# Routing-rank accumulation moved to spare columns of the Q/O PSUM tile, with the tensor and vector slot order rearranged around it

A Trainium2 kernel in raw Bass, reviewed for correctness before it was run.

## The reference

~~~python
import numpy as np
import jax
import jax.numpy as jnp
def _softmax(x, axis=-1):
    return jax.nn.softmax(x, axis=axis)
def _gelu(x):
    return jax.nn.gelu(x, approximate=True)
def _silu(x):
    return jax.nn.silu(x)
def _sigmoid(x):
    return jax.nn.sigmoid(x)
def _layernorm(x, axis=-1, eps=1e-05):
    m = jnp.mean(x, axis=axis, keepdims=True)
    v = jnp.var(x, axis=axis, keepdims=True)
    return (x - m) / jnp.sqrt(v + eps)
def _scatter_add(tgt, idx, src, axis=0):
    return tgt.at[idx].add(src)
def _segment_sum(src, seg, n):
    return jax.ops.segment_sum(src, seg, n)
kernel_name = 'mk_flamingo_gated_d1_seqx_r4_c4e83a'
def setup_inputs(seed: int=0):
    np.random.seed(seed)
    _w = jnp.asarray
    def _rec_inputs():
        import jax
        import jax.numpy as jnp
        _rk = jax.random.key(seed)
        x = 7.22e-05 + 1 * jax.random.normal(jax.random.fold_in(_rk, 1), (8, 512, 256), jnp.float32)
        _lenS = 512 - jax.random.randint(jax.random.fold_in(_rk, 7), (8,), 0, max(1, 512 // 4) + 1, jnp.int32)
        _lenS2 = 512 - jax.random.randint(jax.random.fold_in(_rk, 8), (8,), 0, max(1, 512 // 4) + 1, jnp.int32)
        _ctx_1024P = jax.random.normal(jax.random.fold_in(_rk, 11), (8, 16, 256), jnp.float32)
        _ctx_1024c = jax.random.dirichlet(jax.random.fold_in(_rk, 511), 0.3 * jnp.ones((16,), jnp.float32), (8, 512))
        _ctx_1024t = jnp.einsum('bsk,bkd->bsd', _ctx_1024c, _ctx_1024P)
        _ctx_1024t = _ctx_1024t * jax.lax.rsqrt(jnp.mean(jnp.square(_ctx_1024t)) + 1e-12) * 0.953939
        ctx_1024 = 4.13588e-05 + 0.999923 * (_ctx_1024t + 0.3 * jax.random.normal(jax.random.fold_in(_rk, 611), (8, 512, 256), jnp.float32))
        _g = jax.random.normal(jax.random.fold_in(_rk, 9001), (2, 1), jnp.float32)
        _g = jnp.sign(_g) * jnp.maximum(jnp.abs(_g), 1.0) + (_g == 0) * 1.0
        g_xattn = _g[0]
        g_ffn = _g[1]
        return (x, ctx_1024, g_xattn, g_ffn)
    x, ctx_1024, g_xattn, g_ffn = _rec_inputs()
    def _L0_xattn_setup():
        import jax, jax.numpy as jnp
        import numpy as np
        D_EMB = 256
        N_HEADS = 16
        D_K = D_EMB // N_HEADS
        B, L = (4, 512)
        key = jax.random.key(seed)
        kx, kc, kq, kk, kv, ko = jax.random.split(key, 6)
        bound = float(np.sqrt(3.0 / D_EMB))
        uni = lambda k: jax.random.uniform(k, (D_EMB, D_EMB), jnp.float32, -bound, bound)
        return {'x': jax.random.normal(kx, (B, L, D_EMB), jnp.float32), 'context': jax.random.normal(kc, (B, L, D_EMB), jnp.float32), 'Wq': uni(kq), 'Wk': uni(kk), 'Wv': uni(kv), 'Wo': uni(ko)}
    _L0_xattn_all = _L0_xattn_setup()
    _L0_xattn_in = {k: v for k, v in _L0_xattn_all.items() if k in ('Wq', 'Wk', 'Wv', 'Wo')}
    del _L0_xattn_all
    def _L0_ffn_setup():
        import jax, jax.numpy as jnp
        import numpy as np
        H = 256
        I = 256
        E = 8
        key = jax.random.key(seed)
        ks = jax.random.split(key, 8)
        s = 0.02
        x = jax.random.normal(ks[0], (4, 512, H), dtype=jnp.float32)
        Wg = jax.random.normal(ks[1], (H, E), dtype=jnp.float32) * s
        bg = jnp.zeros((E,), dtype=jnp.float32)
        W1 = jax.random.normal(ks[2], (E, H, I), dtype=jnp.float32) * s
        b1 = jnp.zeros((E, I), dtype=jnp.float32)
        W2 = jax.random.normal(ks[3], (E, I, H), dtype=jnp.float32) * s
        b2 = jnp.zeros((E, H), dtype=jnp.float32)
        return {'x': x, 'Wg': Wg, 'bg': bg, 'W1': W1, 'b1': b1, 'W2': W2, 'b2': b2}
    _L0_ffn_all = _L0_ffn_setup()
    _L0_ffn_in = {k: v for k, v in _L0_ffn_all.items() if k in ('Wg', 'bg', 'W1', 'b1', 'W2', 'b2')}
    del _L0_ffn_all
    return {'x': x, 'ctx_1024': ctx_1024, 'g_xattn': g_xattn, 'g_ffn': g_ffn, 'L0_xattn_Wq': _L0_xattn_in['Wq'], 'L0_xattn_Wk': _L0_xattn_in['Wk'], 'L0_xattn_Wv': _L0_xattn_in['Wv'], 'L0_xattn_Wo': _L0_xattn_in['Wo'], 'L0_ffn_Wg': _L0_ffn_in['Wg'], 'L0_ffn_bg': _L0_ffn_in['bg'], 'L0_ffn_W1': _L0_ffn_in['W1'], 'L0_ffn_b1': _L0_ffn_in['b1'], 'L0_ffn_W2': _L0_ffn_in['W2'], 'L0_ffn_b2': _L0_ffn_in['b2']}
def reference(x, ctx_1024, g_xattn, g_ffn, L0_xattn_Wq, L0_xattn_Wk, L0_xattn_Wv, L0_xattn_Wo, L0_ffn_Wg, L0_ffn_bg, L0_ffn_W1, L0_ffn_b1, L0_ffn_W2, L0_ffn_b2):
    import jax
    import jax.numpy as jnp
    def _L0_xattn_ref(x, context, Wq, Wk, Wv, Wo):
        import jax, jax.numpy as jnp
        import numpy as np
        D_EMB = 256
        N_HEADS = 16
        D_K = D_EMB // N_HEADS
        B, L = (4, 512)
        b, length, d = x.shape
        Q = (x @ Wq.T).reshape(b, length, N_HEADS, D_K).swapaxes(-2, -1)
        K = (context @ Wk.T).reshape(b, length, N_HEADS, D_K).swapaxes(-2, -1)
        V = (context @ Wv.T).reshape(b, length, N_HEADS, D_K).swapaxes(-2, -1)
        qk = jnp.einsum('blih,bljh->blij', Q, K) / jnp.sqrt(jnp.asarray(D_K, x.dtype))
        attn = jax.nn.softmax(qk, axis=-1)
        valued = jnp.einsum('blij,bljh->blih', attn, V)
        concat = valued.swapaxes(-2, -1).reshape(b, length, d)
        return concat @ Wo.T
    def _L0_ffn_ref(x, Wg, bg, W1, b1, W2, b2):
        import jax, jax.numpy as jnp
        import numpy as np
        H = 256
        I = 256
        E = 8
        B, S, Hd = x.shape
        xf = x.reshape(-1, Hd)
        logits = xf @ Wg + bg
        gates = jax.nn.softmax(logits, axis=-1)
        idx = jnp.argmax(gates, axis=-1)
        h = jax.nn.gelu(jnp.einsum('th,ehi->tei', xf, W1) + b1, approximate=False)
        y = jnp.einsum('tei,eih->teh', h, W2) + b2
        out = jnp.take_along_axis(y, idx[:, None, None], axis=1)[:, 0, :]
        return out.reshape(B, S, Hd)
    x = x + jnp.tanh(g_xattn[0]) * _L0_xattn_ref(_layernorm(x, axis=-1), ctx_1024, L0_xattn_Wq, L0_xattn_Wk, L0_xattn_Wv, L0_xattn_Wo)
    x = x + jnp.tanh(g_ffn[0]) * _L0_ffn_ref(_layernorm(x, axis=-1), L0_ffn_Wg, L0_ffn_bg, L0_ffn_W1, L0_ffn_b1, L0_ffn_W2, L0_ffn_b2)
    return x
_drawn_inputs = setup_inputs
def setup_inputs(seed=0):
    import zlib
    import numpy as np
    out = dict(_drawn_inputs(seed))
    spreads = {'L0_ffn_bg': (0.0, 0.1), 'L0_ffn_b1': (0.0, 0.493), 'L0_ffn_b2': (0.0, 0.1)}
    factors = {}
    for name, (base, spread) in spreads.items():
        noise = np.random.default_rng([zlib.crc32(name.encode()), seed]).standard_normal(out[name].shape)
        drawn = base * np.exp(spread * noise) if base else spread * noise
        out[name] = jnp.asarray(drawn.astype(out[name].dtype))
    for name, factor in factors.items():
        out[name] = (out[name] * factor).astype(out[name].dtype)
    return out
~~~

## The kernel before

This version passed the check below.

Parts that the change does not touch are left out, as marked.

~~~python
from contextlib import ExitStack
import concourse.bass as bass
from concourse import mybir
ALU = mybir.AluOpType
ACT = mybir.ActivationFunctionType
AX = mybir.AxisListType
F32 = mybir.dt.float32
BF16 = mybir.dt.bfloat16
I32 = mybir.dt.int32
U32 = mybir.dt.uint32
P = 128
D = 256
KC = D // P
H = 16
EPS = 1e-5
T8 = 8
E = 8
DE = D + E
RING = 8
OUT = 4
EARLY = 2 * RING
SPREAD = 16 * T8
WARM = 7
LATE = 16 * (E // 2) * 3
W1 = KC * D + KC
W1_RING = 4
MEAN, RSTD, TOK = D + E, D + E + 1, D + E + 2
ROW = D + E + 4
C_ID, C_TRI, C_REV, C_BASE, C_TRI8 = 0, P, 2 * P, 2 * P + 8, 2 * P + 16
C_TOK = C_TRI8 + 64
C_NUM = C_TOK + 32
C_BLK = C_NUM + E * 32
C_END = C_BLK + 2
def wait(eng, sem, value):
    if isinstance(value, int) and value <= 0:
        return
    eng.wait_ge(sem, value)
def wait_apart(eng, sem, value, passed):
    if isinstance(value, int) and value <= 0:
        return
    eng.wait_ge(sem, value)
    eng.sem_inc(passed, 1)
class Steps:
    def __init__(self, eng, sem, call, per_call):
        self.eng, self.sem, self.base, self.per, self.at = eng, sem, call * per_call, per_call, 0
    def then(self, ins, passed=None):
        ins.then_inc(self.sem, 1)
        self.at += 1
        assert self.at <= self.per
        if passed is None:
            self.eng.wait_ge(self.sem, self.base + self.at)
        else:
            wait_apart(self.eng, self.sem, self.base + self.at, passed)
def flamingo_block(nc, x, x_t, ctx_t, g_x, g_f, w_kv, w_qg, w_o, wo_t, bg, w1b, w2, b2, consts, out):
    tokens = x.shape[0]
    tiles = tokens // P
    pairs = tiles // 2
    region = P + tokens
    blocks = tiles + E - 1
    last_pair = pairs - 1
    last_batch = pairs // 2 - 1
    early_tiles = 2 * (last_pair - 3)
    assert EARLY * P <= early_tiles * P - E * (P - 1)
    x_v = x.rearrange("(p j) d -> p j d", p=P)
    rows = nc.dram_tensor("routed_rows", (E * region, ROW), F32).ap()
    with ExitStack() as stack:
        def sb(name, shape, dt=F32):
            return stack.enter_context(nc.sbuf_tensor("sb_" + name, shape, dt))
        def ps(name, shape):
            return stack.enter_context(nc.psum_tensor("ps_" + name, shape, F32))
        def sem(name):
            return stack.enter_context(nc.semaphore(name))
# ... lines 73 to 142 left out
        tab = sb("tab", [P, 2, 64], I32)
        w1_all = sb("w1_all", [P, E, W1])
        w1_sb = [kb[0][:].rearrange("p t f -> p (t f)")[:, W1 * i:W1 * (i + 1)] for i in range(W1_RING)]
        spare = wkv[:].rearrange("p v k c -> p (v k c)")
        xb = [sb(f"xb_{i}", [P, ROW])[:] for i in range(RING - 3)] + [spare[:, ROW * i:ROW * (i + 1)] for i in range(3)]
        xbn = [ct[0][:, i].rearrange("p s t -> p (s t)") for i in range(2)]
        xbt = [ct[1][:, i] for i in range(2)]
        ht = [sb(f"ht_{i}", [P, KC, P]) for i in range(2)]
        yo = [sb(f"yo_{i}", [P, D]) for i in range(2)]
        yf = [y_k[0][:, D * i:D * (i + 1)] for i in range(2)] + [q_n[:, i, :] for i in range(2)]
        tok_i = [sb(f"tok_i_{i}", [P, 1], U32) for i in range(OUT)]
        so = ps("so", [P, 512])
        av = ps("av", [P, 512])
        tr = ps("tr", [P, 512])
        to = ps("to", [P, 512])
        pr = ps("pr", [P, 1024])
        qo = ps("qo", [P, 1024])
        x_t_ps = [pr[:, 512 * i:512 * i + D] for i in range(2)]
        h_ps = [so[:, 0:D], tr[:, 0:D]]
        y_ps = [av[:, 0:D], to[:, 0:D]]
        lap_ps = qo[:, 960:992]
        def rows_of(j):
            return xs[j // 2][:, 2 * (j % 2):2 * (j % 2) + 2, :]
        def row_numbers(m):
            first = 4 if isinstance(m, int) and m == last_batch else 0
            return pos_i[:, first:first + 4]
        def rank_ps(m, first, end):
            bank = qo[:, 448:512] if isinstance(m, int) and m == last_batch else av
            return bank[:, first:end]
        cst_in, gate_in, late_in = sem("cst_in"), sem("gate_in"), sem("late_in")
        wkv_in, wq_in, wo_in = [sem(f"wkv_in{v}") for v in range(2)], sem("wq_in"), sem("wo_in")
        x_in = [sem(f"x_in{i}") for i in range(2)]
        xt_in = [sem(f"xt_in{i}") for i in range(2)]
        ct_in = [sem(f"ct_in{i}") for i in range(2)]
        kb_in = [sem(f"kb_in{i}") for i in range(2)]
        vb_in = [sem(f"vb_in{i}") for i in range(2)]
        kb_clear = [sem(f"kb_clear{i}") for i in range(2)]
        vb_clear = [sem(f"vb_clear{i}") for i in range(2)]
        const_step, consts_ok, zero_ok = sem("const_step"), sem("consts_ok"), sem("zero_ok")
        tanh_ok, mean_done, wqg_ok = sem("tanh_ok"), sem("mean_done"), sem("wqg_ok")
        wog_done, wog_ok = sem("wog_done"), sem("wog_ok")
        passed_dve, passed_pool = sem("passed_dve"), sem("passed_pool")
        ln_step, ln_var, ln_pow, qn_done = sem("ln_step"), sem("ln_var"), sem("ln_pow"), sem("qn_done")
        q_done, kv_done, k0_done = sem("q_done"), sem("kv_done"), sem("k0_done")
        yq_out, yk_out, yv_out = sem("yq_out"), sem("yk_out"), sem("yv_out")
        score_done = sem("score_done")
        max_done, sub_done, exp_done = sem("max_done"), sem("sub_done"), sem("exp_done")
        at_done, at_out = sem("at_done"), sem("at_out")
        sum_done, inv_done, rt_done = sem("sum_done"), sem("inv_done"), sem("rt_done")
        av_done = sem("av_done")
        om_done = sem("om_done")
        cn_done, ot_done, ot_out, wo_done = sem("cn_done"), sem("ot_done"), sem("ot_out"), sem("wo_done")
        res_step, res_var, res_pow = sem("res_step"), sem("res_var"), sem("res_pow")
        pick_step, oh_done, rank_done = sem("pick_step"), sem("oh_done"), sem("rank_done")
        pos_step, rank_read, pos_done = sem("pos_step"), sem("rank_read"), sem("pos_done")
        routed = sem("routed")
        pad_in = sem("pad_in")
# ... lines 200 to 209 left out
        block = stack.enter_context(nc.Block())
        def slots(eng, pre, slot, end=None, first=2, last=2, step=2):
            pre()
            for k in range(first):
                slot(k, k % step, k // 2)
            with eng.Fori(0, (pairs - first - last) // step) as turn:
                for k in range(first, first + step):
                    slot(step * turn + k, k % step, step // 2 * turn + k // 2)
            for k in range(pairs - last, pairs - 2 if end else pairs):
                slot(k, k % step, k // 2)
            if end:
                end()
        def has(k, shift):
            return not isinstance(k, int) or 0 <= k + shift < pairs
        def block_slots(eng, slot, skew, first=EARLY):
            with eng.Fori(first // RING, blocks // RING) as turn:
# ... lines 226 to 229 left out
        def divide(eng, n):
            eng.wait_ge(om_done, n + 1)
            eng.wait_ge(rt_done, n + 1)
            wait(eng, ot_done, n)
# ... lines 234 to 241 left out
        def load_ct(eng, n, i):
            wait(eng, kv_done, n - 1 if not isinstance(n, int) or n > 1 else 0)
            eng.dma_start(ct[i][:].rearrange("p a b c -> p (a b c)"),
                          ctx_t[bass.ds(n, 1)].rearrange("a p f -> p (a f)")).then_inc(ct_in[i], 16)
        def load_xt(eng, n, i):
            wait(eng, q_done, n - 1 if not isinstance(n, int) or n > 1 else 0)
            eng.dma_start(xt[i][:].rearrange("p a b c -> p (a b c)"),
                          x_t[bass.ds(n, 1)].rearrange("a p f -> p (a f)")).then_inc(xt_in[i], 16)
# ... lines 250 to 253 left out
        def spread_v(eng, n, i, blocks_of):
            wait(eng, av_done, n - 1 if not isinstance(n, int) or n > 1 else 0)
            eng.wait_ge(yv_out, n + 1)
            for t in blocks_of:
# ... lines 258 to 260 left out
        def _(sp):
# ... lines 262 to 291 left out
            with sp.Fori(1, E // 2 + 1) as turn:
# ... lines 293 to 295 left out
                slot(2 * turn + 1, 1)
            for k in range(E + 2, pairs - 2):
                late_w1(2 * (k - E - 2))
                spread_k(sp, k + 2, k % 2, range(T8))
                spread_v(sp, k + 2, k % 2, range(0, T8, 2) if k + 2 == last_pair else range(T8))
            def fetch(b, q, turn):
                row = sp.value_load(tab[0:1, 0, bass.ds(b, 1)], min_val=0, max_val=(E - 1) * region + tokens)
# ... lines 303 to 308 left out
            sp.wait_ge(tab_done, 2)
            sp.wait_ge(routed, 32 * pairs)
            sp.wait_ge(pad_in, 16 * E // 2)
            block_slots(sp, fetch, 0)
# ... lines 313 to 315 left out
        def _(pe):
# ... lines 317 to 334 left out
                    last.then_inc(done, 1)
            def project_q(n, i):
                wait(pe, qn_done, n)
                wait(pe, res_step, 3 * (n - 3) + 1 if not isinstance(n, int) or n > 2 else 0)
                project_264(xt[i], wqg_c, qo, q_done)
            def project_q_last():
                pe.wait_ge(xt_in[1], 16 * (pairs // 2))
                pe.wait_ge(yk_out, pairs)
                pe.wait_ge(yv_out, pairs)
                project_264(xt[1], wqg_c, pr, q_done)
            def scores(n, i):
                pe.wait_ge(yq_out, n + 1)
                wait(pe, sub_done, n)
                for r in range(4):
                    for u in range(2):
                        for q in range(4):
                            b = 16 * u + 4 * q + r
                            last = pe.matmul(so[32 * q:32 * q + 32, r * P:(r + 1) * P],
                                             lhsT=y_q[:, 4 * q + r, u:u + 2, :].rearrange("p a b -> p (a b)"),
                                             rhs=kb[i][:, :, H * b:H * b + H], start=(u == 0), stop=(u == 1))
                last.then_inc(score_done, 1)
            def transpose_a(n):
                pe.wait_ge(exp_done, n + 1)
                wait(pe, at_out, n)
                for r in range(4):
                    last = pe.transpose(tr[:, r * P:(r + 1) * P], pe_x[:, r * P:(r + 1) * P], ident)
                last.then_inc(at_done, 1)
            def values(n, i, batch):
                pe.wait_ge(at_out, n + 1)
                wait(pe, om_done, n)
                if batch is not None:
                    pe.wait_ge(rank_read, 2 * batch + 2)
                for r in range(4):
                    for u in range(2):
                        for q in range(4):
                            b = 16 * u + 4 * q + r
                            last = pe.matmul(av[32 * q:32 * q + 32, r * P:(r + 1) * P],
                                             lhsT=at[:, 4 * r + q, u:u + 2, :].rearrange("p a b -> p (a b)"),
                                             rhs=vb[i][:, :, H * b:H * b + H], start=(u == 0), stop=(u == 1))
                last.then_inc(av_done, 1)
            def transpose_o(n):
                pe.wait_ge(cn_done, n + 1)
                wait(pe, ot_out, n)
                if isinstance(n, int) and n == 0:
                    pe.wait_ge(wog_ok, 1)
                for kc in range(KC):
                    for u in range(2):
                        q = (kc * 2 + u) * P
                        last = pe.transpose(to[:, q:q + P],
                                            cn[:, u, 8 * kc:8 * kc + 8, :].rearrange("p h i -> p (h i)"), ident)
                last.then_inc(ot_done, 1)
            def project_o(n):
                pe.wait_ge(ot_out, n + 1)
                pe.wait_ge(qn_done, n + 3)
                if isinstance(n, int) and n == 0:
                    pe.wait_ge(wog_ok, 1)
                project_264(ot, wog, qo, wo_done)
            def project_o_13(s):
                if s == 0:
                    pe.wait_ge(ot_out, last_pair - 1)
                    pe.wait_ge(res_step, 3 * (last_pair - 3) + 1)
                project_264(ot, wog, qo, wo_done, (s,))
            def project_o_14(s):
                if s == 0:
                    pe.wait_ge(ot_out, last_pair)
                    pe.wait_ge(qn_done, pairs)
                project_264(ot_14, wog, pr, wo_done, (s,))
            def project_o_15(s):
                if s == 0:
                    pe.wait_ge(ot_out, pairs)
                    pe.wait_ge(res_step, 3 * (last_pair - 2) + 1)
                project_264(ot, wog, qo, wo_done, (s,))
            def ranks(m):
                pe.wait_ge(oh_done, m + 1)
                if not isinstance(m, int) or m < last_batch:
                    pe.wait_ge(om_done, 2 * m + 3 if not isinstance(m, int) or m < last_batch - 1 else pairs)
                pe.matmul(rank_ps(m, 0, 5 * E), lhsT=tri[:], rhs=oh_b[:].rearrange("p s e -> p (s e)"), start=True, stop=False)
                for s in range(4):
                    last = pe.matmul(rank_ps(m, (s + 1) * E, 5 * E), lhsT=ones[:],
                                     rhs=oh_b[:, s].unsqueeze(1).broadcast_to([P, 4 - s, E]), start=False, stop=(s == 3))
                last.then_inc(rank_done, 1)
            def slot(k, q, t):
                pe.wait_ge(*landed(kb_in, q, t, 0, SPREAD))
                scores(k, q)
                if has(k, 2):
                    pe.wait_ge(*landed(ct_in, q, t, 2, 16))
                    pe.wait_ge(yk_out, k + 2)
                    pe.wait_ge(yv_out, k + 2)
                    project_kv(k + 2, q, 0)
                if has(k, -1):
                    transpose_o(k - 1)
                if has(k, 1):
                    pe.wait_ge(*landed(xt_in, q, t, 1, 16))
                    project_q(k + 1, 1 - q)
                transpose_a(k)
                batch = t - 1 if q == 1 and has(k, -3) else None
                if batch is not None:
                    ranks(batch)
                if has(k, 2):
                    project_kv(k + 2, q, 1)
                if has(k, -1):
                    project_o(k - 1)
                if isinstance(k, int) and k == 0:
                    wo_gates()
                pe.wait_ge(*landed(vb_in, q, t, 0, SPREAD))
                values(k, q, batch)
            def wo_gates():
                pe.wait_ge(wo_in, 32)
                for hc in range(KC):
                    for kc in range(KC):
                        last = pe.matmul(to[:, hc * E:(hc + 1) * E], lhsT=wo_sb[:, kc, hc * P:(hc + 1) * P],
                                         rhs=wqg_c[:, kc, D:DE], start=(kc == 0), stop=(kc == KC - 1))
                last.then_inc(wog_done, 1)
            def warm():
                pe.wait_ge(const_step, 1)
                for _ in range(WARM):
                    pe.matmul(av[:, 0:P], lhsT=mean_w[:], rhs=mean_w[:], start=True, stop=True)
            def pre():
                warm()
                pe.wait_ge(ct_in[0], 16)
                pe.wait_ge(wkv_in[0], 16)
                for s in range(2):
                    project_first(0, s)
                pe.wait_ge(wq_in, 16)
                for kc in range(KC):
                    last = pe.matmul(qo[:, 0:DE], lhsT=mean_w[:], rhs=wqg[:, kc, :], start=(kc == 0), stop=(kc == KC - 1))
                last.then_inc(mean_done, 1)
                pe.wait_ge(wkv_in[1], 16)
                project_first(1, 0)
                pe.wait_ge(wqg_ok, 1)
                pe.wait_ge(xt_in[0], 16)
                project_q(0, 0)
                project_first(1, 1)
                pe.wait_ge(ct_in[1], 16)
                pe.wait_ge(yk_out, 1)
                project_kv(1, 1, 0)
                pe.wait_ge(yv_out, 1)
                project_kv(1, 1, 1)
                pe.wait_ge(cst_in, 16)
                pe.wait_ge(zero_ok, 1)
            def end():
                n = last_pair - 1
                pe.wait_ge(kb_in[0], SPREAD * (pairs // 2))
                scores(n, 0)
                project_q_last()
                transpose_o(n - 1)
                transpose_a(n)
                project_o_13(0)
                pe.wait_ge(vb_in[0], SPREAD * (pairs // 2))
                values(n, 0, None)
                pe.wait_ge(kb_in[1], SPREAD * (pairs // 2))
                scores(n + 1, 1)
                transpose_o(n)
                project_o_13(1)
                project_o_14(0)
                transpose_a(n + 1)
                project_o_14(1)
                pe.wait_ge(vb_in[1], SPREAD * (pairs // 2))
                values(n + 1, 1, None)
                pe.wait_ge(late_in, LATE)
                pe.wait_ge(tab_done, 1)
                transpose_b(0, 0)
                transpose_b(1, 1)
                layer1(0, 0, 0)
                transpose_o(n + 1)
                layer1(1, 1, 0)
                transpose_b(2, 0)
                project_o_15(0)
                ranks(last_batch - 1)
                project_o_15(1)
                layer2(0, 0)
                transpose_b(3, 1)
            def transpose_b(b, i):
                pe.wait_ge(xbn_done, b + 1)
                wait(pe, xbt_out, b - 1)
                if isinstance(b, int) and b == 0:
                    pe.wait_ge(res_step, 3 * (last_pair - 1) + 1)
                for kc in range(KC):
                    last = pe.transpose(x_t_ps[i][:, kc * P:(kc + 1) * P], xbn[i][:, kc * P:(kc + 1) * P], ident)
                last.then_inc(xbt_done, 1)
            def layer1(b, q, turn):
                i = q % 2
                pe.wait_ge(xbt_out, b + 1)
                pe.wait_ge(w1_done, b + 1)
                wait(pe, gelu_done, b - 1)
                for ic in range(KC):
# ... lines 521 to 525 left out
            def layer2(b, i):
                ex = pe.value_load(tab[0:1, 1, bass.ds(b, 1)], min_val=0, max_val=E - 1)
                pe.wait_ge(gelu_done, b + 1)
                wait(pe, yb_done, b - 1)
                if isinstance(b, int) and b == 0:
                    pe.wait_ge(rank_read, 2 * last_batch)
                if isinstance(b, int) and b == 1:
                    pe.wait_ge(ot_out, pairs)
                for ic in range(KC):
                    last = pe.matmul(y_ps[i], lhsT=ht[i][:, ic, :],
# ... lines 536 to 538 left out
            def expert_slot(b, q, turn):
                i = q % 2
                known = isinstance(b, int)
                if not known or b < blocks:
                    layer1(b, q, turn)
                if not known or b > 0:
                    layer2(b - 1, 1 - i)
                if not known or b + 2 < blocks:
                    transpose_b(b + 2, i)
            slots(pe, pre, slot, end)
            for b in range(2, EARLY):
                if b == 4:
                    layer1(4, 4, 0)
                    layer2(3, 1)
                    pe.wait_ge(res_step, 3 * last_pair + 1)
                    ranks(last_batch)
                    transpose_b(6, 0)
                else:
                    expert_slot(b, b % RING, b // RING)
                if b == RING + 4:
# ... lines 559 to 562 left out
        def _(act):
            def scale_q(n, src=qo):
                act.wait_ge(q_done, n + 1)
                act.wait_ge(ln_pow, n + 1)
# ... lines 567 to 578 left out
            def copy_ot(n, dst=ot):
                act.wait_ge(ot_done, n + 1)
                if dst is ot:
                    wait(act, wo_done, n if not isinstance(n, int) or n < last_pair else n - 1)
                act.copy(dst[:].rearrange("p k s (c t) -> p k (s c) t", c=4),
                         to[:].rearrange("p (k t b) -> p k b t", k=KC, b=T8)).then_inc(ot_out, 1)
            def slot(k, q, t):
                if has(k, 3):
                    load_ct(act, k + 3, 1 - q)
                if has(k, 2):
                    load_x(act, k + 2, q, 16 * (t + 1))
                    load_xt(act, k + 2, q)
                exps(k)
                if has(k, -1):
                    copy_ot(k - 1)
                if has(k, 1):
                    scale_q(k + 1)
                copy_at(k)
# ... lines 597 to 617 left out
            def expert_slot(b, q, turn):
                i = q % 2
                known = isinstance(b, int)
                if not known or b < blocks:
                    gelu(b, q)
                if not known or b + 2 < blocks:
                    copy_xbt(b + 2, i)
                if not known and q == RING - W1_RING + 1:
                    act.wait_ge(tab_done, 2)
                if not known or b + 3 < blocks:
                    copy_w1(b + 3, q + 3)
            def copy_w1(b, q):
# ... lines 630 to 671 left out
        def _(dve):
            def stats_x_1(n, q, t):
                wait(dve, ln_step, 2 * n)
                dve.wait_ge(x_in[q], 16 * (t + 1))
                for s in range(2):
                    last = dve.bn_stats(st[:, s, :], x_sb[:, bass.ds(2 * n + s, 1), 0:D].rearrange("p a d -> p (a d)"))
                last.then_inc(ln_step, 1)
            def stats_x_2(n):
                wait(dve, ln_pow, n)
                wait_apart(dve, ln_step, 2 * n + 1, passed_dve)
                for s in range(2):
                    last = dve.bn_aggr(mv[:, s, :], st[:, s, :])
                last.then_inc(ln_step, 1)
            def turn_k(n, i):
                dve.wait_ge(kv_done, n + 1)
                dve.transpose(y_k[i][:].rearrange("p (t j) -> p j t", j=H),
                              pr[:].rearrange("p (s v h j) -> p v j s h", s=2, v=2, h=H)[:, 0]).then_inc(yk_out, 1)
            def turn_v(n, i):
                dve.transpose(y_v[i][:].rearrange("p (t h) -> p h t", h=H),
                              pr[:].rearrange("p (s v h j) -> p v h s j", s=2, v=2, h=H)[:, 1]).then_inc(yv_out, 1)
# ... lines 692 to 727 left out
            def turn_o(n):
                wait(dve, cn_done, n)
                dve.wait_ge(av_done, n + 1)
                dve.transpose(om[:], av[:].rearrange("p (t h) -> p h t", h=H)).then_inc(om_done, 1)
            def residual(n, j, src=qo):
                if isinstance(n, int) and n == last_pair - 1:
                    dve.wait_ge(routed, 32 * (n - 2))
                else:
                    wait(dve, routed, 32 * (n - 3) if not isinstance(n, int) or n > 3 else 0)
                if isinstance(n, int) and n == 0:
                    dve.wait_ge(tanh_ok, 1)
                dve.wait_ge(wo_done, n + 1)
# ... lines 740 to 778 left out
            def read_ranks(m):
                dve.wait_ge(rank_done, m + 1)
                dve.tensor_tensor(rb[:], rank_ps(m, 0, 4 * E).rearrange("p (s e) -> p s e", s=4), wide(base[:]), ALU.add).then_inc(rank_read, 1)
            def place_1(m):
                dve.wait_ge(rank_read, 2 * m + 1)
                dve.tensor_tensor(base[:], rank_ps(m, 4 * E, 5 * E), base[:], ALU.add).then_inc(rank_read, 1)
                dve.tensor_tensor(rb[:], rb[:], oh_b[:, 0:4, :], ALU.mult).then_inc(pos_step, 1)
            def place_2(m):
                dve.wait_ge(pos_step, 2 * m + 1)
                dve.tensor_reduce(pos[:], rb[:], AX.X, ALU.add).then_inc(pos_step, 1)
            def place_3(m):
                dve.wait_ge(pos_step, 2 * m + 2)
                if not isinstance(m, int) or m < last_batch:
                    wait(dve, routed, 64 * m)
                dve.tensor_copy(row_numbers(m), pos[:]).then_inc(pos_done, 1)
# ... lines 794 to 796 left out
            def tab_1(which, batches_placed):
                dve.wait_ge(rank_read, 2 * batches_placed)
                dve.tensor_scalar(fin[:], base[:], -float(P), None, ALU.add)
                dve.scalar_tensor_tensor(nbm[:], base[:].unsqueeze(2).broadcast_to([P, E, 32]), (1.0 - P, 0.0)[which],
                                         cst[:, C_NUM:C_NUM + E * 32].rearrange("p (e m) -> p e m", e=E),
# ... lines 802 to 809 left out
            def tab_3(which):
                tab_wait(which, 2)
                dve.scalar_tensor_tensor(org[:], nb[:], float(P), start[:] if which else cst[:, C_BASE:C_BASE + E],
                                         ALU.mult, ALU.add)
                dve.tensor_tensor(cmm[:], nb[:].unsqueeze(1).broadcast_to([P, E, E]),
# ... lines 815 to 818 left out
            def tab_5(which):
                tab_wait(which, 4)
                dve.tensor_scalar(past[:], cum[:, 0, :], b_num, None, ALU.is_le)
                dve.scalar_tensor_tensor(org[:], cum[:, 0, :], -float(P), org[:], ALU.mult, ALU.add)
                dve.tensor_tensor(cum[:, 1, :], cum[:, 0, :], nb[:], ALU.subtract).then_inc(tab_step, 1)
# ... lines 824 to 829 left out
            def tab_7(which):
                tab_wait(which, 6)
                dve.tensor_scalar(tab_f[:, 1, 0:1], tab_f[:, 1, 0:1], float(E - 1), None, ALU.min)
                dve.tensor_tensor(at_row[:], at_row[:], mine[:], ALU.mult).then_inc(tab_step, 1)
            def tab_8(which):
# ... lines 835 to 844 left out
            def taken_1():
                tab_wait(0, 5)
                dve.tensor_scalar(cum_e[:], cum[:], float(EARLY), None, ALU.min).then_inc(taken_step, 1)
            def taken_2():
                dve.wait_ge(taken_step, 1)
# ... lines 850 to 860 left out
            def lap_3():
                dve.wait_ge(lap_step, 2)
                dve.tensor_scalar(lap_d[:], cst[:, C_ID:C_ID + 32], lap[:], None, ALU.mult).then_inc(lap_done, 1)
            def lap_4():
                dve.wait_ge(lap_spread, 1)
# ... lines 866 to 881 left out
                dve.scalar_tensor_tensor(yf[j], yo[i][:], tg[:, 1:2], xb[q][:, 0:D], ALU.mult, ALU.add).then_inc(yf_done, 1)
            def slot(k, c, t):
                batch = t - 1 if c % 2 == 1 and has(k, -3) else None
                q = c % 2
                j1, j2, rows_b = (c - 1) % 4, (c - 2) % 4, xs[(c - 3) % 4 // 2]
                if has(k, -1):
                    turn_o(k - 1)
                if has(k, -2):
                    stats_1(k - 2, j2)
                    stats_2(k - 2, j2)
                largest(k)
                shift(k)
                sums(k)
                if batch is not None:
                    pick_1(batch, rows_b)
                invert(k)
                if batch is not None:
                    pick_2(batch)
                turn_inverse(k)
                if batch is not None:
                    pick_3(batch)
                    pick_4(batch)
                    pick_5(batch)
                    pick_6(batch)
                    pick_7(batch)
                if has(k, 1):
                    turn_q(k + 1)
                if batch is not None:
                    read_ranks(batch)
                    place_1(batch)
                if has(k, 2):
                    stats_x_1(k + 2, q, t + 1)
                if batch is not None:
                    place_2(batch)
                    place_3(batch)
                if has(k, 2):
                    wait_k(q, t)
                    turn_k(k + 2, q)
                    stats_x_2(k + 2)
                    wait_v(q, t)
                    turn_v(k + 2, q)
                if isinstance(k, int) and k == 0:
                    setup_late()
                if has(k, -1):
                    residual(k - 1, j1)
            def end():
                n, m = last_pair - 1, last_batch - 1
                turn_o(n - 1)
                stats_1(n - 2, (n - 2) % 4)
                stats_2(n - 2, (n - 2) % 4)
                largest(n)
                shift(n)
                tab_1(0, m)
                sums(n)
                tab_2(0)
                invert(n)
                tab_3(0)
                turn_inverse(n)
                tab_4(0)
                tab_5(0)
                turn_q(n + 1)
                tab_6(0)
                tab_7(0)
                turn_o(n)
                divide(dve, n)
                tab_8(0)
                tab_9(0)
                tab_10(0)
                largest(n + 1)
                shift(n + 1)
                residual(n - 1, (n - 1) % 4)
                stats_1(n - 1, (n - 1) % 4)
                sums(n + 1)
# ... lines 955 to 980 left out
                stats_1(n + 1, (n + 1) % 4)
                place_3(m)
                stats_2(n + 1, (n + 1) % 4)
            def wait_k(q, t):
# ... lines 985 to 987 left out
            def pre():
# ... lines 989 to 1002 left out
                dve.wait_ge(mean_done, 1)
                dve.tensor_tensor(wqg_c[:], wqg[:], qo[:, 0:DE].unsqueeze(1).broadcast_to([P, KC, DE]),
                                  ALU.subtract).then_inc(wqg_ok, 1)
                stats_x_1(0, 0, 0)
                stats_x_2(0)
                turn_first(1)
                stats_x_1(1, 1, 0)
                stats_x_2(1)
                turn_q(0)
                turn_k(1, 1)
                turn_v(1, 1)
                dve.wait_ge(cst_in, 16)
                dve.tensor_copy(tri[:], cst[:, C_TRI:C_TRI + P])
# ... lines 1016 to 1022 left out
            def expert_slot(b, q, turn):
                known = isinstance(b, int)
                if not known or b + 3 < blocks:
                    norm_b(b + 3, (q + 3) % RING, turn + (q + 3) // RING)
                if not known or b > 0:
                    finish(b - 1, (q - 1) % RING, RING // OUT * turn + (q - 1) // OUT)
            slots(dve, pre, slot, end, first=6, step=4)
            dve.wait_ge(late_in, LATE)
            m = last_batch
            expert_slot(1, 1, 0)
            pick_1(m, xs[m % 2])
# ... lines 1034 to 1044 left out
            place_2(m)
            place_3(m)
            expert_slot(5, 5, 0)
            tab_1(1, m + 1)
# ... lines 1049 to 1056 left out
            for b in range(RING, RING + 2):
                expert_slot(b, b % RING, b // RING)
                if b == RING:
                    tab_7(1)
                    tab_8(1)
                else:
                    tab_9(1)
                    tab_10(1)
# ... lines 1065 to 1075 left out
        def _(pool):
            def pow_x(n):
                wait(pool, qn_done, n)
                wait_apart(pool, ln_step, 2 * n + 2, passed_pool)
                pool.tensor_scalar(ve[:], mv[:, :, 1], EPS, None, ALU.add).then_inc(ln_var, 1)
                pool.wait_ge(ln_var, n + 1)
                pool.tensor_tensor(rstd[:], ve[:], neg_half[:], ALU.pow).then_inc(ln_pow, 1)
            def pow_x1(n, j):
                wait(pool, res_pow, n)
                wait_apart(pool, res_step, 3 * n + 3, passed_pool)
                pool.tensor_scalar(ve1[:], rows_of(j)[:, :, RSTD], EPS, None, ALU.add).then_inc(res_var, 1)
                pool.wait_ge(res_var, n + 1)
                pool.tensor_tensor(rows_of(j)[:, :, RSTD], ve1[:], neg_half[:], ALU.pow).then_inc(res_pow, 1)
            def route_tile(j, s, batch):
                c = 2 * (j % 2) + s
                pool.indirect_dma_start(rows, bass.IndirectOffsetOnAxis(ap=row_numbers(batch)[:, c:c + 1], axis=0),
                                        rows_of(j)[:, s, :], None).then_inc(routed, 16)
            def route(j, batch):
                wait_apart(pool, pos_done, batch + 1, passed_pool)
# ... lines 1095 to 1127 left out
            def store(b, q, turn):
                j = q % OUT
                wait_apart(pool, yf_done, b + 1, passed_pool)
                pool.indirect_dma_start(out, bass.IndirectOffsetOnAxis(ap=tok_i[j][:, 0:1], axis=0),
                                        yf[j], None, bounds_check=tokens - 1, oob_is_err=False).then_inc(stored[j], 16)
            slots(pool, pre, slot, end, first=4, last=4, step=4)
            for b in range(EARLY):
# ... lines 1135 to 1140 left out
def kernel(x, ctx_1024, g_xattn, g_ffn, L0_xattn_Wq, L0_xattn_Wk, L0_xattn_Wv, L0_xattn_Wo, L0_ffn_Wg,
# ... lines 1142 to 1181 left out
    aps = [nc.dram_tensor(k, v.shape, mybir.dt.from_np(v.dtype), kind="ExternalInput").ap() for k, v in ins.items()]
    out = nc.dram_tensor("out_rows", (tokens, D), F32, kind="ExternalOutput").ap()
# ... lines 1184 to 1187 left out
~~~

## The change

The per-batch rank matmuls no longer borrow the attention-value bank `av`. Except for the next-to-last batch, they use the unused columns 448:488 of `qo`, issued right after `project_o`, so `values` need not wait for the ranks to be read. On the vector engine the K transpose and LayerNorm statistics now come before the rank read, and the position write `place_3` closes the slot. The aim is to take routing off the critical path of scores, values and the K/V turns.

~~~diff
--- before.py
+++ after.py
@@ -166,9 +166,9 @@
         def row_numbers(m):
             first = 4 if isinstance(m, int) and m == last_batch else 0
             return pos_i[:, first:first + 4]
         def rank_ps(m, first, end):
-            bank = qo[:, 448:512] if isinstance(m, int) and m == last_batch else av
+            bank = av if isinstance(m, int) and m == last_batch - 1 else qo[:, 448:512]
             return bank[:, first:end]
         cst_in, gate_in, late_in = sem("cst_in"), sem("gate_in"), sem("late_in")
         wkv_in, wq_in, wo_in = [sem(f"wkv_in{v}") for v in range(2)], sem("wq_in"), sem("wo_in")
         x_in = [sem(f"x_in{i}") for i in range(2)]
@@ -358,13 +358,11 @@
                 wait(pe, at_out, n)
                 for r in range(4):
                     last = pe.transpose(tr[:, r * P:(r + 1) * P], pe_x[:, r * P:(r + 1) * P], ident)
                 last.then_inc(at_done, 1)
-            def values(n, i, batch):
+            def values(n, i):
                 pe.wait_ge(at_out, n + 1)
                 wait(pe, om_done, n)
-                if batch is not None:
-                    pe.wait_ge(rank_read, 2 * batch + 2)
                 for r in range(4):
                     for u in range(2):
                         for q in range(4):
                             b = 16 * u + 4 * q + r
@@ -405,10 +403,10 @@
                     pe.wait_ge(res_step, 3 * (last_pair - 2) + 1)
                 project_264(ot, wog, qo, wo_done, (s,))
             def ranks(m):
                 pe.wait_ge(oh_done, m + 1)
-                if not isinstance(m, int) or m < last_batch:
-                    pe.wait_ge(om_done, 2 * m + 3 if not isinstance(m, int) or m < last_batch - 1 else pairs)
+                if isinstance(m, int) and m == last_batch - 1:
+                    pe.wait_ge(om_done, pairs)
                 pe.matmul(rank_ps(m, 0, 5 * E), lhsT=tri[:], rhs=oh_b[:].rearrange("p s e -> p (s e)"), start=True, stop=False)
                 for s in range(4):
                     last = pe.matmul(rank_ps(m, (s + 1) * E, 5 * E), lhsT=ones[:],
                                      rhs=oh_b[:, s].unsqueeze(1).broadcast_to([P, 4 - s, E]), start=False, stop=(s == 3))
@@ -426,19 +424,18 @@
                 if has(k, 1):
                     pe.wait_ge(*landed(xt_in, q, t, 1, 16))
                     project_q(k + 1, 1 - q)
                 transpose_a(k)
-                batch = t - 1 if q == 1 and has(k, -3) else None
-                if batch is not None:
-                    ranks(batch)
                 if has(k, 2):
                     project_kv(k + 2, q, 1)
                 if has(k, -1):
                     project_o(k - 1)
+                if q == 1 and has(k, -3):
+                    ranks(t - 1)
                 if isinstance(k, int) and k == 0:
                     wo_gates()
                 pe.wait_ge(*landed(vb_in, q, t, 0, SPREAD))
-                values(k, q, batch)
+                values(k, q)
             def wo_gates():
                 pe.wait_ge(wo_in, 32)
                 for hc in range(KC):
                     for kc in range(KC):
@@ -480,18 +477,18 @@
                 transpose_o(n - 1)
                 transpose_a(n)
                 project_o_13(0)
                 pe.wait_ge(vb_in[0], SPREAD * (pairs // 2))
-                values(n, 0, None)
+                values(n, 0)
                 pe.wait_ge(kb_in[1], SPREAD * (pairs // 2))
                 scores(n + 1, 1)
                 transpose_o(n)
                 project_o_13(1)
                 project_o_14(0)
                 transpose_a(n + 1)
                 project_o_14(1)
                 pe.wait_ge(vb_in[1], SPREAD * (pairs // 2))
-                values(n + 1, 1, None)
+                values(n + 1, 1)
                 pe.wait_ge(late_in, LATE)
                 pe.wait_ge(tab_done, 1)
                 transpose_b(0, 0)
                 transpose_b(1, 1)
@@ -905,26 +902,27 @@
                     pick_6(batch)
                     pick_7(batch)
                 if has(k, 1):
                     turn_q(k + 1)
+                if has(k, 2):
+                    stats_x_1(k + 2, q, t + 1)
+                    wait_k(q, t)
+                    turn_k(k + 2, q)
+                    stats_x_2(k + 2)
                 if batch is not None:
                     read_ranks(batch)
                     place_1(batch)
                 if has(k, 2):
-                    stats_x_1(k + 2, q, t + 1)
+                    wait_v(q, t)
+                    turn_v(k + 2, q)
                 if batch is not None:
                     place_2(batch)
-                    place_3(batch)
-                if has(k, 2):
-                    wait_k(q, t)
-                    turn_k(k + 2, q)
-                    stats_x_2(k + 2)
-                    wait_v(q, t)
-                    turn_v(k + 2, q)
                 if isinstance(k, int) and k == 0:
                     setup_late()
                 if has(k, -1):
                     residual(k - 1, j1)
+                if batch is not None:
+                    place_3(batch)
             def end():
                 n, m = last_pair - 1, last_batch - 1
                 turn_o(n - 1)
                 stats_1(n - 2, (n - 2) % 4)
~~~

## The check

The check is the build for the chip, then a run in the instruction-level simulator with its race detector on. The run must end, and the outputs must be finite and agree with the reference within bounds. The ways it can end:

A. it passes
B. a data race: two accesses to the same memory (SBUF, PSUM or DRAM) that nothing orders, a PSUM bank conflict among them
C. a semaphore race: a wait that different increments can meet, or an increment or clear that is not ordered with a wait and can change what the wait sees
D. deadlock or hang: instructions wait on each other for ever, whether the build finds the cycle, the simulator stops, or the run times out
E. NaN or inf turns up in an output or on the way
F. wrong values: finite, but they differ from the reference by more than the check allows
G. a read of memory that was never written or still holds another tile's data, or an access out of bounds
H. the build refuses the kernel: no space, an operand or instruction that the hardware rules do not allow, or a check of the builder such as low-precision accumulation
I. the chip stops the program with an error

## The review, before the run

Sizes: 4096 tokens give 32 tiles, `pairs` = 16, `last_batch` = 7. Batch b covers pairs 2b and 2b+1 and is placed in slot k = 2b+3. Slots place batches 0 to 5; batches 6 and 7 come later.

**Bank choice.** `rank_ps` gives `av` only for integer m = 6. Loop values of m are symbolic on PE, and integer or symbolic on DVE; both sides get `qo` for 0 to 5 and 7. Batch 6 still waits `om_done >= pairs`, and `layer2(0)` still waits `rank_read >= 2 * last_batch`. Consistent.

**qo bank 0, PE against ACT and DVE.**
- `project_o(k-1)` waits `qn_done >= k+2`, so ACT has finished reading Q(k+1) before `ranks` follows in PE order.
- `residual(k-1)` could collide with the rank matmuls, because `wo_done` rises before them. DVE runs `read_ranks` first, which waits `rank_done`, so it cannot.
- The next writer, `project_q(k+2)` (after slot 13, `project_o_13(0)`), waits `res_step >= 3*(k-1)+1`. That increment follows both rank reads in DVE order, which replaces the removed `rank_read` wait.
- `start=True` clears the bank's written-bits but not its data. The O projection is complete and only read afterwards. Columns 448:488 lie clear of the 264-wide projection.

**base, rb, oh_b, pos.** `place_2` waits `pos_step`, which is incremented after the `base` update, so the next `read_ranks` sees the new `base`. `oh_b` is rewritten only after `rank_done`. Safe.

**Deadlock.** `turn_k(k+2)` needs `project_kv(k+2, q, 1)`, which PE issues before `project_o` and `ranks`. `project_o(k-1)` needs `ot_out` and `qn_done`, neither of which depends on this batch's ranks. `place_3` is later, but the visible DVE work now ahead of it does not need this batch's routes. No cycle found.

**routed, the least trusted place.** Each `route_tile` adds 16, so a pair adds 32 and a batch of four DMAs adds 64. `residual(n)` rewrites the xs rows of pair n-4 after `wait(dve, routed, 32 * (n - 3) ...)`.

For even n this is half a batch. In slot k = 2b+3, n = 2b+2 and the wait is 64b-32. Before the change, `place_3(b)` had already waited `routed >= 64*b` in the same slot, so the half-batch wait was already met when reached. The change moves `place_3` behind `residual`, so the half-batch wait now does the ordering itself.

First case, k = 5: `residual(4)` waits `routed >= 32`. `pos_done` for batch 0 rose at the end of slot 3, so all four batch-0 DMAs (total 64) may be in flight. DVE has seen no `routed` value yet, since earlier waits are zero. Any two of the four DMAs, or partial counts from all of them, can meet 32. One tile from each pair would do it while the other tile of pair 0 is still being read out of `xs[0]`.

The Trainium skill's DMA page says that DMAs sharing a semaphore can fill each other's count, and that the same queue does not order their completion. No visible Pool line makes the second pair's route wait for the first; `route` waits only `pos_done`. The same hole recurs in every odd slot from 5 to 13.

The code already treats this case specially at the tail. For n = `last_pair - 1` = 14, `residual` waits `32 * (n - 2)` = 384, a whole number of batches, instead of 352. There `place_3(6)` also comes after the residual. The odd slots now have that order without that correction.

The underlying hazard is the xs overwrite against a route read. The ambiguous semaphore wait is the more direct report.

**Numerics and shapes.** Unchanged.

A 0.12, B 0.11, C 0.69, D 0.04, E 0.01, F 0.02, G 0.01, H 0.00, I 0.00

Forecast: C

## The result

The version failed with a semaphore race.

~~~text
SemaphoreRace: DVE (I-3913) waits for semaphore $165 routed >= 32, which can be met by Pool (I-5547) (incremented it to 16), Pool (I-5550) (incremented it to 32) and also by Pool (I-5585) (incremented it to 48), Pool (I-5588) (incremented it to 64): on hardware the wait may pass after either.
~~~

## The repair

A later version passed the same check. Against the failing version:

~~~diff
--- before.py
+++ after.py
@@ -901,33 +901,34 @@
                     pick_5(batch)
                     pick_6(batch)
                     pick_7(batch)
                 if has(k, 1):
                     turn_q(k + 1)
                 if has(k, 2):
                     stats_x_1(k + 2, q, t + 1)
                     wait_k(q, t)
                     turn_k(k + 2, q)
-                    stats_x_2(k + 2)
                 if batch is not None:
                     read_ranks(batch)
                     place_1(batch)
                 if has(k, 2):
+                    stats_x_2(k + 2)
+                if batch is not None:
+                    place_2(batch)
+                if has(k, 2):
                     wait_v(q, t)
                     turn_v(k + 2, q)
                 if batch is not None:
-                    place_2(batch)
+                    place_3(batch)
                 if isinstance(k, int) and k == 0:
                     setup_late()
                 if has(k, -1):
                     residual(k - 1, j1)
-                if batch is not None:
-                    place_3(batch)
             def end():
                 n, m = last_pair - 1, last_batch - 1
                 turn_o(n - 1)
                 stats_1(n - 2, (n - 2) % 4)
                 stats_2(n - 2, (n - 2) % 4)
                 largest(n)
                 shift(n)
                 tab_1(0, m)
                 sums(n)
~~~

## Which parts matter

Each of these was run through the same check:

- only the part of the repair at lines 910 to 910 (from `stats_x_2(k + 2)`) of the failing version: deadlocked ("DeadlockException: Deadlock detected! / simulate(): machine quiescent with 7 timeline(s) still parked — deadlock: /   core 0 I-110: parked on SemWait { wait: SyncWait { sync_type: semaphore, id: 139, ant_name: Some("yk_out"), wait_mode: sem_ge_imm, wait_value: Some(4), wait_reg: None }, receive_overhead_ns: 0 }")
- only the part of the repair at lines 915 to 915 (from `wait_v(q, t)`) of the failing version: failed with a data race ("RaceCondition: Single-core race (core 0) / WRITE(sb_mv) without proper synchronization with prior op WRITE(sb_mv) which is DVE instruction #39, but this WRITE is only synchronized with DVE instructions through #37. / Prior Instruction I-3657 : DVE BNStatsAggregate out=[dt.float32@sb_mv_set:[[4, 128], [1, 2]]] in=[dt.float32@sb_st_set:[[12, 128], [1, 6]]] ")
- only the part of the repair at lines 918 to 918 (from `place_2(batch)`) of the failing version: deadlocked ("DeadlockException: Deadlock detected! / simulate(): machine quiescent with 9 timeline(s) still parked — deadlock: /   core 0 I-1112: parked on SemWait { wait: SyncWait { sync_type: semaphore, id: 152, ant_name: Some("cn_done"), wait_mode: sem_ge_reg, wait_value: None, wait_reg: Some("PE_tmp_1064") }, receive_overhead_ns: 12 }")
- only the part of the repair at lines 923 to 924 (from `if batch is not None:`) of the failing version: deadlocked ("DeadlockException: Deadlock detected! / simulate(): machine quiescent with 7 timeline(s) still parked — deadlock: /   core 0 I-1223: parked on SemWait { wait: SyncWait { sync_type: semaphore, id: 152, ant_name: Some("cn_done"), wait_mode: sem_ge_reg, wait_value: None, wait_reg: Some("PE_tmp_1061") }, receive_overhead_ns: 12 }")
- the repair without its part at lines 910 to 910 (from `stats_x_2(k + 2)`) of the failing version: failed with a data race ("RaceCondition: Single-core race (core 0) / WRITE(sb_mv) without proper synchronization with prior op WRITE(sb_mv) which is DVE instruction #39, but this WRITE is only synchronized with DVE instructions through #37. / Prior Instruction I-3657 : DVE BNStatsAggregate out=[dt.float32@sb_mv_set:[[4, 128], [1, 2]]] in=[dt.float32@sb_st_set:[[12, 128], [1, 6]]] ")
- the repair without its part at lines 915 to 915 (from `wait_v(q, t)`) of the failing version: deadlocked ("DeadlockException: Deadlock detected! / simulate(): machine quiescent with 7 timeline(s) still parked — deadlock: /   core 0 I-110: parked on SemWait { wait: SyncWait { sync_type: semaphore, id: 139, ant_name: Some("yk_out"), wait_mode: sem_ge_imm, wait_value: Some(4), wait_reg: None }, receive_overhead_ns: 0 }")

## Why

**Counting the wait.** `residual(n)` waits `32 * (n - 3)` on `routed` when n is above 3, except for n = `last_pair - 1`. Each `route_tile` adds 16, so a pair adds 32 and a batch of two pairs adds 64. Among the visible DVE waits, only n = 4 gives 32, because `place_3(m)` waits multiples of 64. On DVE, slots 0 to 5 are unrolled, so `residual(4)` is the call `residual(k - 1, j1)` of slot 5.

**Order in the failing version.** `place_3(0)` is the last call of slot 3. Its `pos_done` increment lets Pool issue all four route DMAs of batch 0, which can bring `routed` to 64. Slot 4's `residual(3)` waits for 0, which `wait` skips. Slot 5's `residual(4)` then waits for 32, and `place_3(1)`, which waits for 64, comes after it.

At that point four DMAs may be outstanding, and DVE asks for half their total. These are the four increments the tool lists, to 16, 32, 48 and 64. The wait is meant to say that pair 0's rows have been read, but the other pair's DMAs can meet it too.

**Why the earlier version passed.** There `place_3(batch)` stood before `residual`. In slot 2b+3 it waited `routed >= 64*b`, so the residual's 64b-32 was already met. The change moved `place_3` behind `residual` and left the smaller wait to do the ordering. By the same arithmetic, slots 7, 9, 11 and 13 have the hole; the tool names only the first.

**The repair.** Two parts bear on the fault: the line at 918, where `place_3(batch)` replaces `place_2(batch)` ahead of `residual`, and the deletion at 923 to 924. Together they put the wait for 64b first again. That wait is unambiguous: Pool's `route` waits `pos_done` for batch + 1, and `place_3(b)` raises `pos_done` only after its own wait. No more than 64b can have been counted by then, so 64b means every earlier DMA is done. This is a cure, not a silenced check.

The moves of `stats_x_2` and `place_2` (910 and 915) touch no `routed` wait. The runs show no need for them beyond the interlock of the repair's parts.

**The part runs.** Each splits a move into a deletion without its insertion, or the reverse.
- Only 910, and the repair without 915, lose `stats_x_2`. `ln_step` stops at 5: four from `pre`, one from slot 0. DVE's slot 1 has `stats_x_1(3)`, which waits for 6, ahead of `turn_k(3)`, the fourth K turn. Whoever waits `yk_out` >= 4 stays parked.
- Only 915, and the repair without 910, run `stats_x_2` twice, which matches the race on `sb_mv`.
- Only 918 loses `place_2`. DVE's `place_3(0)` in slot 3 waits `pos_step` >= 2, while `place_1(0)` has given 1.
- Only 923 to 924 loses `place_3`, so the slots raise no `pos_done`, and the `residual(4)` wait for 32 has no DMA to meet it. In these last two runs the reported `cn_done` wait is on PE, which fits a stop upstream on DVE or on Pool, whose `route` waits `pos_done`; the Pool slot that would settle the path is left out.

None of these isolates the position of `place_3`.

**A smaller repair, not run.** In the failing version, move the last `if batch is not None:` / `place_3(batch)` to just before `residual`, leaving `stats_x_2` and `place_2` alone. Another, not run, is to have `residual` wait `32 * (n - 2)` for every even n above 3, as it already does for n = `last_pair - 1`.

**Not settled.** The evidence does not show whether the failing order of `stats_x_2` and `place_2` would pass once `place_3` is moved. It also does not show which listed increment belongs to which tile, since the Pool lines that call `route_tile` are left out.

## On a chip

It could do harm, though nothing here shows how likely the timing is: if the count reached 32 from a mix of the four DMAs, `residual(4)` could overwrite `xs[0]` rows that a route DMA is still reading, and `routed_rows` would receive a later pair's data. The early count rests on the Trainium skill's DMA page, which reports that DMAs in flight on one semaphore can fill each other's count; the overwrite is inferred from the wait and `rows_of(j)`, since part of `residual`'s body is left out, and no run shows wrong data.

## The review in hindsight

The review was right, and the deciding step was comparing the new position of `place_3` with the `residual` wait: "the half-batch wait now does the ordering itself". It then put numbers on the first case, slot 5 with `residual(4)` waiting for 32 while 64 may be in flight. That is the wait value and the set of four increments the tool reports.

It also noticed that the code already raised the wait to a whole batch for n = 14, which supports the reading. It chose between B and C on the ground that an ambiguous wait is the more direct report, and that held.

One small point: it states that at the tail `place_3(6)` comes after the residual, but the call of `residual(14)` lies in lines left out, so that order is inferred from what is visible of `end`. The verdict does not depend on it.

## What to carry to other kernels

When a call that contains a wait is moved later, list the waits that used to come after it and ask which of them it had made redundant. A smaller wait on the same semaphore may now be the only ordering. If several DMAs that share a semaphore can be in flight, none of them issued behind a wait for another's completion, wait for a value that only the completion of all of them can reach; a partial sum of these names no particular DMA. A larger wait in the same queue gives cover only while it comes before the access it protects.
